# A change to a kernel

A Trainium2 kernel in raw Bass. Each change is traced through the code before it is run; then its result is given, and at the end why.

## The inputs

The reference program's inputs, by name, type and shape:

~~~text
L0_attn_a_x: float32 [2, 2048, 128]
L0_attn_a_Wq: float32 [128, 128]
L0_attn_a_bq: float32 [128]
L0_attn_a_Wk: float32 [128, 128]
L0_attn_a_bk: float32 [128]
L0_attn_a_Wv: float32 [128, 128]
L0_attn_a_bv: float32 [128]
L0_attn_a_Wo: float32 [128, 128]
L0_attn_a_bo: float32 [128]
L0_attn_b_W_up: float32 [128, 128]
L0_attn_b_W_v: float32 [128, 128]
L0_attn_b_W_proj: float32 [128, 128]
L0_attn_b_identity: float32 [128]
L0_attn_b_W_scan_raw: float32 [128, 128]
L0_ffn_Wg: float32 [128, 16]
L0_ffn_w1: float32 [16, 128, 512]
L0_ffn_w2: float32 [16, 512, 128]
~~~

## The kernel

This version passes the check below. Parts that the changes do not touch are left out, as marked.

~~~python
import concourse.bass as bass
from concourse import mybir
from contextlib import ExitStack
fp32 = mybir.dt.float32
bf16 = mybir.dt.bfloat16
i32 = mybir.dt.int32
ALU = mybir.AluOpType
ACT = mybir.ActivationFunctionType
AX = mybir.AxisListType
P = 128
B, T, D = 2, 2048, 128
N = B * T
H = 16
HD = D // H
NT = N // P
# ... lines 16 to 22 stand in the diff
    def then(self, instruction):
        self.n += 1
# ... lines 25 to 34 left out
def finish_stats(nc, steps, st, tmp, mean, var):
# ... lines 36 to 43 left out
    steps.then(nc.vector.scalar_tensor_tensor(out=var, in0=dd, scalar=0.25, in1=m2, op0=ALU.mult, op1=ALU.add))
def project(nc, c, x, Wq, bq, Wk, bk, Wv, bv, Wo, bo, Wscan, q_parts, k_parts):
    CH = 512
    NCH = N // CH
    TC = CH // P
    NB = NT // B
    with ExitStack() as cx:
        def sb(name, shape, dt=fp32):
            return cx.enter_context(nc.sbuf_tensor(name, shape, dt))
        def ps(name, shape=(P, CH)):
            return cx.enter_context(nc.psum_tensor(name, list(shape), fp32))
        sem = stage_semaphores(nc, cx, "project_")
# ... lines 56 to 75 left out
        w_loaded, b_loaded, made = sem("w_loaded"), sem("b_loaded"), sem("made")
# ... lines 77 to 88 left out
        def _(sp):
            for ch in range(NCH):
                sp.dma_start(c.X[:, ch * TC:(ch + 1) * TC, :], x_t[:, ch * TC:(ch + 1) * TC, :])\
                  .then_inc(x_loaded[ch // (NCH // B)], 16)
# ... lines 93 to 106 left out
            for k in range(4):
                sp.wait_ge(stored[k], 32 + 32 * (NCH // 4))
        @block.gpsimd
        def _(pool):
            for t, value in ((c.ident, 0.0), (c.ident_b, 0.0), (c.causal, 0.0), (c.select, 0.0),
                             (ones, 1.0)):
                nc.gpsimd.memset(t[:], value).then_inc(made, 1)
            pool.wait_ge(made, 5)
            for m in (c.ident, c.ident_b):
                nc.gpsimd.affine_select(out=m[:], in_=m[:], compare_op=ALU.not_equal, fill=1.0, base=0,
                                        pattern=[[-1, P]], channel_multiplier=1).then_inc(made, 1)
            def hide(rows, kind, half, base):
                step = 1 if kind else -1
                nc.gpsimd.affine_select(out=c.causal[rows, kind, half, :], in_=c.causal[rows, kind, half, :],
                                        compare_op=ALU.is_ge, fill=MASKED, base=step * -base, pattern=[[step, P]],
                                        channel_multiplier=-step).then_inc(made, 1)
# ... lines 123 to 125 left out
            pool.wait_ge(made, 11)
            nc.gpsimd.memset(c.causal[0:P // 2], 0.0).then_inc(made, 1)
            pool.wait_ge(made, 12)
# ... lines 129 to 131 left out
            for g in range(4):
                pool.wait_ge(made, 16 + g)
# ... lines 134 to 155 left out
        def _(dve):
            dve.sem_inc(v_done, 2)
            steps = Steps(dve, stat_steps)
# ... lines 159 to 198 left out
            nc.vector.tensor_copy(c.S[:, 1, :], psT[0][:, 0:D]).then_inc(norm_dve, 1)
            dve.wait_ge(norm_dve, 3)
        @block.scalar
        def _(act):
# ... lines 203 to 214 left out
            with act.Fori(0, NCH // 4) as it:
                for k in range(4):
# ... lines 217 to 219 left out
                    nc.scalar.activation(xnT[u][:], psT[u][:], ACT.Copy).then_inc(xT_copied, 1)
# ... lines 221 to 229 left out
        def _(pe):
# ... lines 231 to 235 left out
            pe.wait_ge(made, 7)
# ... lines 237 to 263 left out
            pe.wait_ge(xT_copied, NCH + 2)
            nc.tensor.transpose(psT[0][:, 0:D], c.S[:, 0, :], c.ident[:]).then_inc(norm_pe, 1)
def constants(nc, cx, c):
    def sb(name, shape, dt=fp32):
        return cx.enter_context(nc.sbuf_tensor(name, shape, dt))
    c.ident = sb("ident", [P, P])
    c.ident_b = sb("ident_b", [P, P], bf16)
    c.X = sb("X", [P, NT, D])
    c.S = sb("S_pair", [P, 2, D])
def attention_tensors(nc, cx, c):
    def sb(name, shape, dt=fp32):
        return cx.enter_context(nc.sbuf_tensor(name, shape, dt))
# ... lines 276 to 282 left out
def attend(nc, c, q_parts, k_parts, max_dram):
    NH = B * H
    NQ = T // P
    G = 4
# ... lines 287 to 294 left out
    GP = G // 2
    DIAGONALS = ((4,), (2, 2), (1, 1, 2), (1, 1, 1, 1))
    STEPS, MAXES = [], []
    for g in range(G):
        kts, diagonal_kts = list(range(4 * g)), list(range(4 * g, 4 * g + 4))
        tiles = [(i, ck) for ck in range(g) for i in range(4 * g, 4 * g + 4)]
        diagonal_tiles = [(i, g) for i in range(4 * g + 3, 4 * g - 1, -1)]
        for count in DIAGONALS[g]:
            for own, below, order in ((kts, diagonal_kts, STEPS), (tiles, diagonal_tiles, MAXES)):
                batch = [own.pop(0) for _ in range(4 - count)] + [below.pop(0) for _ in range(count)]
                order += [(g, kt) for kt in batch] if order is STEPS else batch
    NS = len(STEPS)
    NBATCH = NS // 4
    MIDDLE = 2
    GROUP_END = {g: sum(4 * f + 4 for f in range(g + 1)) // 4 - 1 for g in range(G)}
# ... lines 310 to 317 stand in the diff
    with ExitStack() as cx:
        def sb(name, shape, dt=fp32):
            return cx.enter_context(nc.sbuf_tensor(name, shape, dt))
        def ps(name, shape=(P, 512), dt=fp32):
            return cx.enter_context(nc.psum_tensor(name, list(shape), dt))
        sem = stage_semaphores(nc, cx, "attend_")
# ... lines 324 to 331 left out
        max_rows = [sb(f"max_rows{f}", [NQ, P], bf16) for f in range(2)]
        O_sb = [sb(f"O_sb{u}", [P, QW]) for u in range(2)]
# ... lines 334 to 344 stand in the diff
        ps_misc = ps("ps_misc")
        comb3 = ps_misc[:, 0:NQ * VW].rearrange("p (i w) -> p i w", w=VW)
        comb5 = ps_misc[:, 0:NQ * VW].rearrange("p (g o t w) -> p g o t w", g=GP, o=2, w=VW)
        newton_ps = ps_misc[:, 256:512]
# ... lines 349 to 352 left out
        ones_loaded, made, v_staged = sem("ones_loaded"), sem("made"), sem("v_staged")
        max_scored, max_reduced = sem("max_scored"), sem("max_reduced")
        neg_max_steps = sem("neg_max_steps")
        rows_in_psum = sem("rows_in_psum")
# ... lines 357 to 363 stand in the diff
            section(0, 0, 0, 0, True, True)
            with engine.Fori(0, (NH - 2) // UNROLL) as it:
                for u in range(1, UNROLL + 1):
                    section(it * UNROLL + u, it * 2 + u // R, u % R, u % 2, True, True)
            section(NH - 1, (NH - 1) // R, (NH - 1) % R, (NH - 1) % 2, True, False)
# ... lines 369 to 372 left out
        def preceding(j, r):
            return (j - 1, R - 1) if r == 0 else (j, r - 1)
# ... lines 375 to 387 stand in the diff
                rows, cols = bass.ds(s % H * HD, HD), bass.ds(s // H * T, T)
                for stack, parts, order in ((Q[r], q_parts, (0, 0, 0, 1, 1, 2)), (K[r], k_parts, (0, 1, 2, 0, 1, 0))):
                    for row, a in enumerate(order):
                        sp.dma_start(stack[p * HALF + row * HD:p * HALF + (row + 1) * HD, :], parts[a, rows, cols])\
                          .then_inc(stacks_loaded[r], 16)
            def place_max_rows(s, j, r, p, f):
                if f:
                    sp.wait_ge(misc_read, reads(s, "rows1") + 1)
                else:
                    sp.wait_ge(misc_read, reads(s - 1, "rows0") + 1)
# ... lines 398 to 402 left out
            def section(s, j, r, p):
                place_max_rows(s, j, r, p, 1)
                if not isinstance(s, int) or s < NH - 2:
                    sp.wait_ge(scored, s * NS)
# ... lines 407 to 411 left out
            sp.wait_ge(made, FILLED)
# ... lines 413 to 419 left out
            with sp.Fori(0, (NH - 2) // UNROLL - 1) as it:
                for u in range(1, UNROLL + 1):
                    section(it * UNROLL + u, it * 2 + u // R, u % R, u % 2)
            for s in range(NH - 1 - UNROLL, NH):
                section(s, s // R, s % R, s % 2)
        @block.gpsimd
        def _(pool):
            n = 0
            for t, value in [(t, 0.0) for t in Vp] + [(t, LEAST) for t in chunk_max] + [(probs0, 0.0), (ones_row, 1.0)]:
                nc.gpsimd.memset(t[:], value).then_inc(made, 1)
                n += 1
# ... lines 431 to 438 stand in the diff
            def section(s, j, r, p, exp, nxt):
                if nxt:
                    h, b = (s + 1) % H, (s + 1) // H
# ... lines 442 to 452 stand in the diff
            dve.sem_inc(max_reduced, AHEAD)
            dve.wait_ge(made, MADE)
            def negate_maxima(s, r, f):
                half = neg_max_b[r][:, f]
                nc.vector.tensor_reduce(neg_max[r][:, f, :], chunk_max[r][:, f * NQ // 2:(f + 1) * NQ // 2, :],
                                        axis=AX.X, op=ALU.max, negate=True).then_inc(neg_max_steps, 1)
# ... lines 459 to 463 left out
            def normalise(s):
                dve.wait_ge(combined, s * GP)
                nc.vector.reciprocal(inv[:], comb3[:, :, HD]).then_inc(inv_done, 1)
                dve.wait_ge(inv_done, s)
# ... lines 468 to 478 stand in the diff
                for k, (i, ck) in enumerate(MAXES if nxt else []):
                    dve.wait_ge(max_scored, (s + 1) * NS + (k + 1))
                    scores, out = ps_max[(k + r1) % R], chunk_max[r1][:, i, ck:ck + 1]
                    w = QW if ck < i // 4 else (i % 4 + 1) * P
                    nc.vector.tensor_reduce(out, scores[:, 0:w], axis=AX.X, op=ALU.max).then_inc(max_reduced, 1)
# ... lines 484 to 499 stand in the diff
        @block.scalar
        def _(act):
            act.wait_ge(made, FILLED)
            def copy_rows(s, j, r, f):
                act.wait_ge(rows_in_psum, s * 2 + (f + 1))
                wait(act, max_rows_stored[f], s * 16)
                nc.scalar.activation(max_rows[f][:], rows_ps, ACT.Copy).then_inc(misc_read, 1)
            def copy_groups(s, gp):
                batches = s * NBATCH + (GROUP_END[2 * gp + 1] + 1)
                act.wait_ge(pv_done, batches)
                wait(act, combined, s * GP + (gp - 1))
# ... lines 511 to 517 stand in the diff
                    wait(act, pv_done, s * NBATCH + (1 - NBATCH if n == 0 else n - 3 if n <= 3 else n - 2))
                    for q in range(4):
                        k = 4 * n + q
                        g, kt = STEPS[k]
                        q0 = max(0, kt - 4 * g) * P
# ... lines 523 to 537 stand in the diff
                            copy_groups(s - 1, GP - 1)
                    if n == GROUP_END[1] + 1:
                        copy_groups(s, 0)
            sections(act, section)
            copy_groups(NH - 1, GP - 1)
        @block.tensor
        def _(pe):
            pe.wait_ge(made, MADE)
# ... lines 546 to 578 left out
            def scores(s, j, r, p, k, exp, nxt):
                j1, r1 = following(j, r)
                diagonal = STEPS[k][1] >= 4 * STEPS[k][0]
                if exp:
# ... lines 583 to 588 left out
                    wait(pe, exp_done, s * NS + (k - 2))
                if nxt:
                    if k == 0:
                        pe.wait_ge(stacks_loaded[r1], j1 * 192 + 192)
                    pe.wait_ge(max_reduced, (s + 1) * NS + (AHEAD + k - 2))
# ... lines 594 to 602 left out
            def products(s, r, n):
                pe.wait_ge(exp_done, s * NS + 4 * (n + 1))
# ... lines 605 to 608 left out
                first, last_batch = (any(STEPS[4 * n + q][1] == kt for q in range(4)) for kt in (0, 4 * g + 3))
                if first and not odd:
                    wait(pe, o_copied, s * GP + g // 2)
                cols = slice(0, 32) if odd else slice(VW, VW + 32)
                for q in range(4):
                    kt = STEPS[4 * n + q][1]
                    q0 = max(0, kt - 4 * g) * P if n else 0
                    src = probs[:, n % 3 * 4 + q, q0:] if n else probs0[:, q, :]
# ... lines 617 to 639 stand in the diff
                    misc("rows1")
                    turn_rows(s, r, 1)
                    if not first:
# ... lines 643 to 674 stand in the diff
    with ExitStack() as cx:
        sem = stage_semaphores(nc, cx, "project_out_")
# ... lines 677 to 682 left out
        def _(pe):
# ... lines 684 to 704 left out
        def _(act):
            for ch in range(NCH):
# ... lines 707 to 709 left out
                nc.scalar.activation(aT[ch % 2][:], psT[ch % 2][:], ACT.Copy).then_inc(aT_copied, 1)
        @block.vector
        def _(dve):
            for ch in range(NCH):
                dve.wait_ge(y_in_psum, ch + 1)
# ... lines 715 to 725 stand in the diff
    S2 = CAP // P
    FT = F // P
    JH = J // 2
    HALF_STEPS = 15
    with ExitStack() as cx:
        def sb(n, shape, dt=fp32):
            return cx.enter_context(nc.sbuf_tensor(f"{name}_{n}", shape, dt))
        def ps(n, shape):
            return cx.enter_context(nc.psum_tensor(f"{name}_{n}", shape, fp32))
        sem = stage_semaphores(nc, cx, f"{name}_")
        X = c.X
        Wg_sb = sb("Wg", [P, E_])
# ... lines 738 to 751 left out
        earlier = [sb(f"earlier{h}", [P, E_, (h + 1) * JH]) for h in range(2)]
# ... lines 753 to 759 left out
        w1_sb = sb("w1", [P, E_, F])
        w2_sb = sb("w2", [P, E_, FT, D])
# ... lines 762 to 767 left out
        psH = [ps(f"psH{u}", [P, 1024]) for u in range(2)]
# ... lines 769 to 771 left out
        wg_loaded, made, blanked, blank_made = (sem(n) for n in ("wg_loaded", "made", "blanked", "blank_made"))
        stats, steps_done, std_done = sem("stats"), sem("steps"), sem("std_done")
        xs_in_psum, xsT_copied, logits_in_psum = (sem(n) for n in ("xs_in_psum", "xsT_copied", "logits_in_psum"))
        xs_ready, rows_copied, exp_done, counts_in_psum, counted = (
            sem(n) for n in ("xs_ready", "rows_copied", "exp_done", "counts_in_psum", "counted"))
        slots_ready, scattered = sem("slots_ready"), sem("scattered")
        w_loaded, d_loaded = sem("w_loaded"), sem("d_loaded")
# ... lines 779 to 784 stand in the diff
            sp.dma_start(Wg_sb[:], Wg).then_inc(wg_loaded, 16)
            for e in range(0, E_, 2):
                sp.dma_start(w1_sb[:, e:e + 2, :], w1[e:e + 2, :, :].rearrange("e m f -> m e f")).then_inc(w_loaded, 16)
                sp.dma_start(w2_sb[:, e:e + 2, :, :].rearrange("p e f m -> p (e f) m"),
                             w2[e:e + 2, :, :].rearrange("e (f p) m -> p (e f) m", p=P)).then_inc(w_loaded, 16)
                if e == 0:
                    sp.wait_ge(blank_made, 2)
                    sp.dma_start(dispatched[0:N, :].rearrange("(p j) w -> p j w", j=J), blank[:]).then_inc(blanked, 16)
                    sp.dma_start(routed[0:N, :].rearrange("(p j) w -> p j w", j=J), blank[:, :, 0:D])\
                      .then_inc(blanked, 16)
            sp.wait_ge(scattered, 16 * J)
            for e in range(0, E_, 2):
                if e:
                    sp.wait_ge(d_loaded, e // 2 * 16)
                sp.dma_start(d_sb[:, e * S2:(e + 2) * S2, :],
                             dispatched[e * CAP:(e + 2) * CAP, :].rearrange("(s p) w -> p s w", p=P)).then_inc(d_loaded, 16)
        @block.gpsimd
        def _(pool):
            nc.gpsimd.memset(blank[:], 0.0).then_inc(blank_made, 1)
            for t in restart:
                nc.gpsimd.memset(t[:], 1.0).then_inc(made, 1)
            nc.gpsimd.memset(up_to[:], 1.0).then_inc(made, 1)
            nc.gpsimd.memset(ones[:], 1.0).then_inc(made, 1)
            nc.gpsimd.memset(onehot[:, 0, :], 0.0).then_inc(made, 1)
            nc.gpsimd.iota(weight[:], pattern=[[0, J], [-1, E_]], base=E_, channel_multiplier=0,
# ... lines 810 to 815 stand in the diff
                           allow_small_or_imprecise_dtypes=True).then_inc(blank_made, 1)
            for t in restart:
                nc.gpsimd.memset(t[:, :, 0:1], 0.0).then_inc(made, 1)
            nc.gpsimd.affine_select(out=up_to[:], in_=up_to[:], compare_op=ALU.is_ge, fill=0.0, base=0,
                                    pattern=[[1, P]], channel_multiplier=-1).then_inc(made, 1)
            pool.wait_ge(blanked, 32)
            for half in range(2):
                pool.wait_ge(rows_copied, (half + 1) * NCH // 2)
                pool.wait_ge(slots_ready, 3 * (half + 1))
                for j in range(half * JH, (half + 1) * JH):
                    pool.indirect_dma_start(dispatched, bass.IndirectOffsetOnAxis(ap=slot_i[:, j:j + 1], axis=0),
# ... lines 827 to 836 left out
        def _(dve):
            steps = Steps(dve, steps_done)
            for j in range(J):
                nc.vector.bn_stats(st[:, j:j + 1, :], X[:, j:j + 1, :]).then_inc(stats, 1)
# ... lines 841 to 844 left out
            def normalise(half):
                for ch in range(half * NCH // 2, (half + 1) * NCH // 2):
# ... lines 847 to 849 left out
                    for i in range(TC):
                        j = ch * TC + i
                        nc.vector.tensor_scalar(xs[ch % 4][:, i, :], X[:, j, :], mean[:, j:j + 1], rstd[:, j:j + 1],
                                                ALU.subtract, ALU.mult).then_inc(xs_ready, 1)
            def route(half):
                tiles = slice(half * JH, (half + 1) * JH)
                per_token = [P, JH, E_]
                dve.wait_ge(logits_in_psum, (half + 1) * NCH // 2)
# ... lines 858 to 860 left out
                nc.vector.tensor_tensor(expd[:, tiles], logits[half], best_b, ALU.subtract).then_inc(slots_ready, 1)
# ... lines 862 to 878 left out
                steps.then(nc.vector.tensor_scalar(first_slot, rank[:, tiles], -float(CAP), float(E_ * CAP - 1), ALU.mult,
                                                   ALU.add))
                steps.then(nc.vector.tensor_tensor(slot, first_slot, loc1, ALU.add))
                steps.then(nc.vector.tensor_tensor(diff, slot, trash, ALU.subtract))
                steps.then(nc.vector.tensor_tensor(slot, diff, valid, ALU.mult))
                steps.then(nc.vector.tensor_tensor(dest, slot, trash, ALU.add))
                nc.vector.tensor_copy(slot_i[:, tiles], dest).then_inc(slots_ready, 1)
                nc.vector.tensor_copy(rows[:, tiles, D], token[:, tiles])
                dve.wait_ge(exp_done, half + 1)
                steps.then(nc.vector.tensor_reduce(total, work[:, tiles], axis=AX.X, op=ALU.add))
                nc.vector.reciprocal(rows[:, tiles, D + 1], total).then_inc(slots_ready, 1)
                assert steps.n == 5 + (half + 1) * HALF_STEPS
            dve.wait_ge(made, 10)
            normalise(0)
# ... lines 893 to 898 stand in the diff
                if e >= 2:
                    dve.wait_ge(y_sent[u], e // 2 * 32)
                nc.vector.tensor_copy(to_row[u][:], d_sb[:, e * S2:(e + 1) * S2, D]).then_inc(ids_done, 1)
                dve.wait_ge(h_in_psum, e * 2 + 2)
                nc.vector.tensor_scalar(hT[u][:, FT // 2:, :].rearrange("p f s -> p (f s)"), psH[u][:, F:], 0.0, None,
                                        ALU.max).then_inc(h_dve, 1)
                dve.wait_ge(y_in_psum, e + 1)
                for s in range(S2):
                    nc.vector.tensor_scalar(y[u][:, s, :], psY[u][:, s * D:(s + 1) * D],
                                            d_sb[:, e * S2 + s, D + 1:D + 2], None, ALU.mult).then_inc(y_done, 1)
        @block.scalar
        def _(act):
            act.wait_ge(steps_done, 4)
            nc.scalar.activation(std[:], var[:], ACT.Sqrt).then_inc(std_done, 1)
            def copy_tokens(ch):
# ... lines 914 to 916 left out
                nc.scalar.activation(xsT[ch % 2][:], psH[ch % 2][:, 0:TC * P], ACT.Copy).then_inc(xsT_copied, 1)
                nc.scalar.activation(rows[:, ch * TC:(ch + 1) * TC, 0:D], xs[ch % 4][:], ACT.Copy)\
                  .then_inc(rows_copied, 1)
            def copy_totals(half):
                tiles = slice(half * JH, (half + 1) * JH)
                act.wait_ge(counts_in_psum, 2 * (half + 1))
                nc.scalar.activation(totals[half][:].rearrange("p e j -> p j e"),
                                     psD[0][:, 0:(half + 1) * JH * E_].rearrange("p (j e) -> p j e", e=E_),
                                     ACT.Copy).then_inc(counted, 1)
                act.wait_ge(slots_ready, 3 * half + 1)
                act.wait_ge(steps_done, 5 + half * HALF_STEPS + 4)
                nc.scalar.activation(work[:, tiles], expd[:, tiles], ACT.Exp).then_inc(exp_done, 1)
            for ch in range(NCH):
                copy_tokens(ch)
# ... lines 931 to 936 stand in the diff
                    act.wait_ge(h_in_psum, e * 2 - 2)
                nc.scalar.activation(dT[e % 2][:], psD[e % 2][:, 0:CAP], ACT.Copy).then_inc(d_copied, 1)
            copy_rows(0)
            copy_rows(1)
            for e in range(E_):
# ... lines 942 to 944 left out
                nc.scalar.activation(hT[e % 2][:, 0:FT // 2, :].rearrange("p f s -> p (f s)"), psH[e % 2][:, 0:F],
# ... lines 946 to 950 left out
        def _(pe):
            pe.wait_ge(wg_loaded, 16)
            def turn_tokens(ch):
                pe.wait_ge(xs_ready, (ch + 1) * TC)
                if ch >= 2:
                    pe.wait_ge(xsT_copied, ch - 1)
# ... lines 957 to 959 left out
            def gate(ch):
                pe.wait_ge(xsT_copied, ch + 1)
                half, first = ch // (NCH // 2), ch % (NCH // 2) * TC
# ... lines 963 to 973 left out
            pe.wait_ge(made, 10)
            turn_tokens(0)
            for ch in range(NCH):
                if ch + 1 < NCH:
                    turn_tokens(ch + 1)
                gate(ch)
                if ch == NCH - 3:
# ... lines 981 to 986 stand in the diff
                    pe.wait_ge(d_copied, e - 1)
                for s in range(S2):
                    last = nc.tensor.transpose(psD[e % 2][:, s * P:(s + 1) * P], d_sb[:, e * S2 + s, 0:D], c.ident[:])
                last.then_inc(d_in_psum, 1)
            def up(e):
# ... lines 992 to 995 left out
                for f in range(FT):
                    last = nc.tensor.matmul(psH[e % 2][:, f * CAP:(f + 1) * CAP], w1_sb[:, e, f * P:(f + 1) * P],
# ... lines 998 to 1022 left out
SC = 4
CW = N // SC // P
SHIFTS = [1 << k for k in range(T.bit_length() - 1)]
RMS_EPS = 1e-8
def scan_tensors(nc, cx, c):
    def sb(name, shape, dt=fp32):
        return cx.enter_context(nc.sbuf_tensor(name, shape, dt))
# ... lines 1030 to 1039 left out
def scan_inputs(nc, c, routed, W_up, W_v, W_proj, identity):
    with ExitStack() as cx:
        def sb(name, shape, dt=fp32):
            return cx.enter_context(nc.sbuf_tensor(name, shape, dt))
        def ps(name):
            return cx.enter_context(nc.psum_tensor(name, [P, CW * P], fp32))
        sem = stage_semaphores(nc, cx, "scan_inputs_")
# ... lines 1047 to 1062 left out
        def _(sp):
            for ch in range(SC):
                sp.dma_start(c.L[ch][:], token_rows(routed, ch)).then_inc(loaded[ch], 16)
# ... lines 1066 to 1071 left out
        def _(pool):
            for ch in range(SC):
                pool.wait_ge(loaded[ch], 16)
                nc.gpsimd.tensor_tensor(c.X2[:, ch], c.X2[:, ch], c.L[ch][:], ALU.add).then_inc(summed, 1)
        @block.vector
        def _(dve):
# ... lines 1078 to 1080 left out
            tiles = c.X
            for ch in range(SC):
                dve.wait_ge(summed, ch + 1)
                for j in range(CW):
                    i = ch * CW + j
                    nc.vector.bn_stats(st[:, i:i + 1, :], tiles[:, i:i + 1, :]).then_inc(stats, 1)
# ... lines 1087 to 1108 left out
        def _(act):
# ... lines 1110 to 1123 left out
        def _(pe):
# ... lines 1125 to 1148 left out
def scan(nc, c):
    LA, LW, CE = LANES, W_LANE, CW * D
    NS = len(SHIFTS)
    G = NS * SC
# ... lines 1153 to 1156 left out
    with ExitStack() as cx:
        def sb(name, shape, dt=fp32):
            return cx.enter_context(nc.sbuf_tensor(name, shape, dt))
        def ps(name, width):
            return cx.enter_context(nc.psum_tensor(name, [P, width], fp32))
        sem = stage_semaphores(nc, cx, "scan_")
# ... lines 1163 to 1194 left out
        def wait(engine, semaphore, value):
            if not isinstance(value, int) or value > 0:
                engine.wait_ge(semaphore, value)
# ... lines 1198 to 1200 left out
        def _(sp):
            def shift_in(ch, shift):
                left, own = c.L[ch], c.q[:, ch]
                first = ch % (SC // B) == 0
# ... lines 1205 to 1233 left out
        def _(pool):
# ... lines 1235 to 1243 left out
        def _(dve):
# ... lines 1245 to 1289 left out
        def _(act):
# ... lines 1291 to 1337 left out
        def _(pe):
            def section(g, s, ch, head):
# ... lines 1340 to 1374 left out
                if reached(g, 2):
                    pe.wait_ge(weighed, g * 2 - 2)
                    wait(pe, zT_copied, (g - 2) * 2)
# ... lines 1378 to 1386 left out
                if reached(g, 2):
                    wait(pe, x_new, g - 2)
# ... lines 1389 to 1392 left out
                if head:
                    for half in range(2):
                        wait(pe, weighed, g * 2 + (half - 1))
# ... lines 1396 to 1401 left out
def scan_outputs(nc, c):
    with ExitStack() as cx:
        def ps(name):
            return cx.enter_context(nc.psum_tensor(name, [P, CW * P], fp32))
        sem = stage_semaphores(nc, cx, "scan_outputs_")
# ... lines 1407 to 1412 left out
        def _(pool):
            for ch in range(SC):
                if ch >= 2:
                    pool.wait_ge(gT_in_psum, ch - 1)
                nc.gpsimd.tensor_tensor(c.U[ch % 2][:], c.q[:, ch], c.v2[:, ch], ALU.mult).then_inc(gated, 1)
        @block.tensor
        def _(pe):
# ... lines 1420 to 1434 left out
        def _(act):
            for ch in range(SC):
# ... lines 1437 to 1439 left out
                nc.scalar.activation(c.UT[ch % 2][:], psT[ch % 2][:], ACT.Copy).then_inc(gT_copied, 1)
        @block.vector
        def _(dve):
            for ch in range(SC):
                dve.wait_ge(y_in_psum, ch + 1)
                nc.vector.tensor_tensor(c.X2[:, ch].rearrange("p j d -> p (j d)"), psY[ch % 2][:],
                                        c.X2[:, ch].rearrange("p j d -> p (j d)"), ALU.add).then_inc(y_done, 1)
            dve.wait_ge(y_done, SC)
def final_sum(nc, c, routed, out):
    with ExitStack() as cx:
        r_sb = [cx.enter_context(nc.sbuf_tensor(f"r_last{ch}", [P, CW, D], fp32)) for ch in range(SC)]
        sem = stage_semaphores(nc, cx, "final_sum_")
# ... lines 1452 to 1455 left out
        def _(sp):
            for ch in range(SC):
                sp.dma_start(r_sb[ch][:], token_rows(routed, ch)).then_inc(loaded[ch], 16)
# ... lines 1459 to 1463 left out
        def _(dve):
# ... lines 1465 to 1468 left out
def hybrid_layer(nc, x, Wq, bq, Wk, bk, Wv, bv, Wo, bo, W_up, W_v, W_proj, identity, W_scan_raw, Wg, w1, w2, out):
# ... lines 1470 to 1472 left out
    dispatched = [nc.dram_tensor(f"dispatched{k}", [2 * N, ROW], fp32).ap() for k in range(2)]
    routed = [nc.dram_tensor(f"routed{k}", [2 * N, D], fp32).ap() for k in range(2)]
    class Shared:
        pass
    c = Shared()
    with ExitStack() as cx:
        constants(nc, cx, c)
        with ExitStack() as cx_attention:
            attention_tensors(nc, cx_attention, c)
# ... lines 1482 to 1494 stand in the diff
        "L0_attn_b_W_scan_raw", "L0_ffn_Wg", "L0_ffn_w1", "L0_ffn_w2"]
def kernel(**inputs):
# ... lines 1497 to 1512 left out
~~~

## The check

Each version is built for the chip and then run in the instruction-level simulator with its race detector on. The run must end, and the outputs must be finite and agree with the reference within bounds. A version can fail by a data race, a semaphore race, a deadlock, NaN or inf, wrong values, a read of memory that it has not written, or a refusal by the build. The simulator fills memory that was never written with NaN and refuses most reads of bytes that still belong to an earlier tile.

## Change 1, to the kernel above

~~~diff
--- before.py
+++ after.py
@@ -16,7 +16,10 @@
 EPS = 1e-5
 MASKED = -1e30
 LEAST = -3e38
-NEWTON = (15 / 8, -10 / 8, 3 / 8)
+SPREAD = (3.4445, -4.7750, 2.0315)
+SETTLE = (15 / 8, -10 / 8, 3 / 8)
+POLAR = [SPREAD] * 14 + [SETTLE] * 3
+POLAR_LEAD = POLAR_LAST = 5
 class Steps:
     def __init__(self, engine, semaphore, base=0):
         self.engine, self.semaphore, self.base, self.n = engine, semaphore, base, 0
@@ -310,8 +313,11 @@
     AHEAD = 16 * NS
     FILLED, MADE = 2 * R + 2, 3 * R + 3
     FIRST_MAXES = 12
-    TURN_SECOND, COMBINE_LAST, TURN_FIRST, COMBINE_FIRST = 2, 12, 20, 24
-    NEWTON_A, NEWTON_AA, NEWTON_X = 8, 16, 32
+    TURN_SECOND, TURN_FIRST = 2, 20
+    COMBINE_LAST, COMBINE_FIRST = (11, 16), (28, 32)
+    LEAD, LEAD_STEP = [("A", 0), ("AA", 3), ("X", 6)], 8
+    LAST, LAST_STEP = [("A", 0), ("AA", 1), ("X", 3)], 4
+    assert set(POLAR[:POLAR_LEAD + POLAR_LAST]) == {SPREAD}
     assert len(set(MAXES)) == NS and all(i < NQ // 2 for i, ck in MAXES[:FIRST_MAXES])
     assert all((kt >= 4 * g) == (ck == i // 4) and (kt < 4 * g or kt - 4 * g == 3 - i % 4)
                for (g, kt), (i, ck) in zip(STEPS, MAXES))
@@ -334,11 +340,9 @@
         inv = sb("inv", [P, NQ])
         ones_row = sb("ones_row", [2, T], bf16)
         A = sb("A_newton", [P, D])
-        A_b = sb("A_b", [P, D])
         Z = sb("Z_newton", [P, D])
         Y = sb("Y_newton", [P, D])
         a_ident = sb("a_ident", [P, D])
-        b_tile = sb("b_tile", [P, D])
         ps_max = [ps(f"ps_max{u}") for u in range(R)]
         ps_s = [ps(f"ps_s{u}") for u in range(R)]
         ps_o = ps("ps_o")
@@ -357,7 +361,7 @@
         scored, exp_done, pv_done, o_copied = sem("scored"), sem("exp_done"), sem("pv_done"), sem("o_copied")
         combined, inv_done = sem("combined"), sem("inv_done")
         misc_read = sem("misc_read")
-        newton_mm, newton_pool = sem("newton_mm"), sem("newton_pool")
+        polar_mm, polar_z = sem("polar_mm"), sem("polar_z")
         block = cx.enter_context(nc.Block())
         def sections(engine, section):
             section(-1, -1, 2, 1, False, True)
@@ -375,13 +379,22 @@
         def wait(engine, semaphore, value):
             if not isinstance(value, int) or value > 0:
                 engine.wait_ge(semaphore, value)
+        LEAD_AT = {LEAD_STEP * i + at: (i, name) for i in range(POLAR_LEAD) for name, at in LEAD}
+        LEAD_EVENTS = [f"{name}{i}" for k, (i, name) in sorted(LEAD_AT.items())]
+        LEAD_EVENTS.insert(sum(k <= TURN_FIRST for k in LEAD_AT), "rows0")
+        LEAD_READS = len(LEAD_EVENTS)
+        LAST_AT = {COMBINE_LAST[1] + 2 + LAST_STEP * i + at: (i, name) for i in range(POLAR_LAST) for name, at in LAST}
+        LAST_EVENTS = [f"{name}{i}" for k, (i, name) in sorted(LAST_AT.items())]
+        assert len(LEAD_AT) == 3 * POLAR_LEAD and len(LAST_AT) == 3 * POLAR_LAST and max(LAST_AT) < NS
         def reads(s, name, nxt=True):
             if not isinstance(s, int) or s > 0:
-                order = ["rows1", "A", "comb", "Y", "rows0", "X", "end"]
+                order = ["rows1", "comb", "rows0", "end"]
                 if not nxt:
-                    order.remove("rows0")
-                return s * 6 + order.index(name)
-            return ["rows0 of head 0", "rows1", "A", "Y", "rows0", "X", "end"].index(name) if s == 0 else 0
+                    order = ["rows1", "comb"] + LAST_EVENTS + ["end"]
+                return s * 3 + LEAD_READS - 1 + order.index(name)
+            if s == 0:
+                return LEAD_READS + ["rows1", "rows0", "end"].index(name)
+            return LEAD_EVENTS.index(name)
         @block.sync
         def _(sp):
             def load(s, j, r, p):
@@ -431,8 +444,7 @@
             pool.wait_ge(made, n)
             for t in Vp:
                 nc.gpsimd.memset(t[:, :, VW + HD:VW + HD + 1], 1.0).then_inc(made, 1)
-            nc.gpsimd.memset(b_tile[:], NEWTON[1])
-            nc.gpsimd.tensor_scalar(a_ident[:], c.ident[:], NEWTON[0], None, ALU.mult).then_inc(made, 1)
+            nc.gpsimd.tensor_scalar(a_ident[:], c.ident[:], SPREAD[0], None, ALU.mult).then_inc(made, 1)
             pool.wait_ge(made, n + R + 1)
             assert (n, n + R + 1) == (FILLED, MADE)
             nc.gpsimd.tensor_tensor(c.X[:], c.X[:], c.bo_rows[:].unsqueeze(1).broadcast_to([P, NT, D]), ALU.add)
@@ -442,11 +454,6 @@
                     wait(pool, pv_done, (s - 1) * NBATCH + 1)
                     nc.gpsimd.tensor_copy(Vp[(r + 1) % R][:, :, VW:VW + HD], c.V[:, bass.ds(h, 1), bass.ds(b * 4, 4), :, :]
                                           .rearrange("p h c i d -> p (h c i) d")).then_inc(v_staged, 1)
-                if exp:
-                    pool.wait_ge(misc_read, reads(s, "A") + 1)
-                    nc.gpsimd.tensor_tensor(A_b[:], A[:], b_tile[:], ALU.mult).then_inc(newton_pool, 1)
-                    pool.wait_ge(newton_pool, s * 2 + 1)
-                    nc.gpsimd.tensor_tensor(Z[:], A_b[:], a_ident[:], ALU.add).then_inc(newton_pool, 1)
             sections(pool, section)
         @block.vector
         def _(dve):
@@ -468,11 +475,23 @@
                 nc.vector.tensor_tensor(c.A_out[:, :, bass.ds(s - 1, 1), :].rearrange("p i s d -> p i (s d)"),
                                         comb3[:, :, 0:HD], inv[:].unsqueeze(2).broadcast_to([P, NQ, HD]), ALU.mult)\
                   .then_inc(misc_read, 1)
-            def newton(s):
-                dve.wait_ge(newton_mm, s * 3 + 2)
-                dve.wait_ge(newton_pool, s * 2 + 2)
-                nc.vector.scalar_tensor_tensor(out=Y[:], in0=newton_ps[:, 0:D], scalar=NEWTON[2], in1=Z[:],
-                                               op0=ALU.mult, op1=ALU.add).then_inc(misc_read, 1)
+            def polar(s, i, name, nxt):
+                first = 0 if nxt else POLAR_LEAD
+                if name == "A":
+                    if not nxt:
+                        dve.wait_ge(polar_mm, (first + i) * 3 + 1)
+                        nc.vector.tensor_copy(A[:], newton_ps[:, 0:D]).then_inc(misc_read, 1)
+                    dve.wait_ge(misc_read, reads(s, f"A{i}", nxt) + 1)
+                    nc.vector.scalar_tensor_tensor(out=Z[:], in0=A[:], scalar=SPREAD[1], in1=a_ident[:], op0=ALU.mult,
+                                                   op1=ALU.add).then_inc(polar_z, 1)
+                if name == "AA":
+                    dve.wait_ge(polar_mm, (first + i) * 3 + 2)
+                    dve.wait_ge(polar_z, first + i + 1)
+                    nc.vector.scalar_tensor_tensor(out=Y[:], in0=newton_ps[:, 0:D], scalar=SPREAD[2], in1=Z[:],
+                                                   op0=ALU.mult, op1=ALU.add).then_inc(misc_read, 1)
+                if name == "X" and not nxt:
+                    dve.wait_ge(polar_mm, (first + i) * 3 + 3)
+                    nc.vector.tensor_copy(c.S[:].rearrange("p a d -> p (a d)"), newton_ps).then_inc(misc_read, 1)
             def section(s, j, r, p, exp, nxt):
                 first = isinstance(s, int) and s <= 0
                 r1 = (r + 1) % R
@@ -484,16 +503,17 @@
                     if k == FIRST_MAXES - 1:
                         dve.wait_ge(max_reduced, (s + 1) * NS + (AHEAD + k + 1))
                         negate_maxima(s + 1, r1, 0)
-                    if k == COMBINE_LAST + 2 and exp and not first:
+                    if k == COMBINE_LAST[1] + 1 and exp and not first:
                         normalise(s)
-                    if k == NEWTON_AA + 1 and exp:
-                        newton(s)
+                    if not exp and k - 1 in LEAD_AT:
+                        polar(s, *LEAD_AT[k - 1], True)
                 if nxt:
                     dve.wait_ge(max_reduced, (s + 1) * NS + (AHEAD + NS))
                     negate_maxima(s + 1, r1, 1)
                 else:
                     normalise(s)
-                    newton(s)
+                    for k, (i, name) in sorted(LAST_AT.items()):
+                        polar(s, i, name, False)
             sections(dve, section)
             normalise(NH)
             dve.wait_ge(misc_read, reads(NH - 1, "end", False) + 1)
@@ -511,7 +531,18 @@
                 nc.scalar.activation(O_sb[gp][:], ps_o[:], ACT.Copy).then_inc(o_copied, 1)
             def section(s, j, r, p, exp, nxt):
                 if not exp:
-                    copy_rows(0, 0, 0, 0)
+                    for k in range(NS):
+                        if k in LEAD_AT:
+                            i, name = LEAD_AT[k]
+                            if name == "A":
+                                act.wait_ge(polar_mm, i * 3 + 1)
+                                nc.scalar.activation(A[:], newton_ps[:, 0:D], ACT.Copy).then_inc(misc_read, 1)
+                            if name == "X":
+                                act.wait_ge(polar_mm, i * 3 + 3)
+                                nc.scalar.activation(c.S[:].rearrange("p a d -> p (a d)"), newton_ps, ACT.Copy)\
+                                  .then_inc(misc_read, 1)
+                        if k == TURN_FIRST:
+                            copy_rows(0, 0, 0, 0)
                     return
                 first = isinstance(s, int) and s == 0
                 for n in range(NBATCH):
@@ -523,15 +554,8 @@
                         dst = (probs0[:, q, q0:] if n == 0 else probs[:, n % 3 * 4 + q, q0:])
                         act.wait_ge(scored, s * NS + (k + 1))
                         nc.scalar.activation(dst, ps_s[(k + r) % R][:, q0:], ACT.Exp, scale=SCALE).then_inc(exp_done, 1)
-                        if k == NEWTON_A:
-                            act.wait_ge(newton_mm, s * 3 + 1)
-                            nc.scalar.activation(A[:], newton_ps[:, 0:D], ACT.Copy).then_inc(misc_read, 1)
                         if k == TURN_FIRST + 1 and nxt:
                             copy_rows(s + 1, *following(j, r), 0)
-                        if k == NEWTON_X + 1:
-                            act.wait_ge(newton_mm, s * 3 + 3)
-                            nc.scalar.activation(c.S[:].rearrange("p a d -> p (a d)"), newton_ps, ACT.Copy)\
-                              .then_inc(misc_read, 1)
                     if n == 0:
                         copy_rows(s, j, r, 1)
                         if not first:
@@ -617,23 +641,37 @@
                     last = nc.tensor.matmul(ps_o[32 * q:32 * q + 32, q0:], Vp[r][:, kt, cols], src,
                                             start=first and not odd, stop=last_batch and odd)
                 last.then_inc(pv_done, 1)
-            def combine(s, gp):
+            def combine(s, gp, tiles):
                 pe.wait_ge(o_copied, s * GP + (gp + 1))
-                for t in range(4):
+                for t in tiles:
                     last = nc.tensor.matmul(comb5[:, gp, :, t, :], O_sb[gp][:, t * P:(t + 1) * P],
                                             c.select[:].rearrange("p (o w) -> p o w", o=2), start=True, stop=True)
-                last.then_inc(combined, 1)
+                if t == 3:
+                    last.then_inc(combined, 1)
             def turn_rows(s, r, f):
                 pe.wait_ge(neg_max_steps, s * 6 + 3 * (f + 1))
                 nc.tensor.transpose(rows_ps, neg_max_b[r][:, f].rearrange("p a i -> p (a i)"), c.ident_b[:])\
                   .then_inc(rows_in_psum, 1)
+            def polar(s, i, name, nxt):
+                wait(pe, misc_read, reads(s, f"{name}{i}", nxt))
+                if name == "A":
+                    nc.tensor.matmul(newton_ps[:, 0:D], c.S[:, 0, :], c.S[:, 0, :], start=True, stop=True)\
+                      .then_inc(polar_mm, 1)
+                if name == "AA":
+                    nc.tensor.matmul(newton_ps[:, 0:D], A[:], A[:], start=True, stop=True).then_inc(polar_mm, 1)
+                if name == "X":
+                    nc.tensor.matmul(newton_ps[:, 0:D], c.S[:, 1, :], Y[:], start=True, stop=True)
+                    nc.tensor.matmul(newton_ps[:, D:], Y[:], c.S[:, 1, :], start=True, stop=True).then_inc(polar_mm, 1)
             def between(s, j, r, k, exp, nxt):
                 first = isinstance(s, int) and s == 0
                 j1, r1 = following(j, r)
                 def misc(name):
                     wait(pe, misc_read, reads(s, name, nxt))
                 if not exp:
+                    if k in LEAD_AT:
+                        polar(s, *LEAD_AT[k], True)
                     if k == TURN_FIRST:
+                        misc("rows0")
                         turn_rows(0, 0, 0)
                     return
                 if k == TURN_SECOND:
@@ -643,32 +681,28 @@
                         products(s - 1, (r - 1) % R, NBATCH - 1)
                 elif k % 4 == MIDDLE:
                     products(s, r, k // 4 - 1)
-                if k == NEWTON_A:
-                    misc("A")
-                    nc.tensor.matmul(newton_ps[:, 0:D], c.S[:, 0, :], c.S[:, 0, :], start=True, stop=True)\
-                      .then_inc(newton_mm, 1)
-                if k == COMBINE_LAST and not first:
+                if k in COMBINE_LAST and not first:
                     misc("comb")
-                    combine(s - 1, GP - 1)
-                if k == NEWTON_AA:
-                    misc("Y")
-                    nc.tensor.matmul(newton_ps[:, 0:D], A[:], A[:], start=True, stop=True).then_inc(newton_mm, 1)
+                    combine(s - 1, GP - 1, range(0, 2) if k == COMBINE_LAST[0] else range(2, 4))
                 if k == TURN_FIRST and nxt:
                     misc("rows0")
                     turn_rows(s + 1, r1, 0)
-                if k == COMBINE_FIRST:
-                    misc("X")
-                    combine(s, 0)
-                if k == NEWTON_X:
-                    nc.tensor.matmul(newton_ps[:, 0:D], c.S[:, 1, :], Y[:], start=True, stop=True)
-                    nc.tensor.matmul(newton_ps[:, D:], Y[:], c.S[:, 1, :], start=True, stop=True).then_inc(newton_mm, 1)
+                if k in COMBINE_FIRST:
+                    if nxt:
+                        misc("end")
+                    else:
+                        wait(pe, misc_read, reads(s, LAST_AT[min(x for x in LAST_AT if x >= k)][1]
+                                                  + str(LAST_AT[min(x for x in LAST_AT if x >= k)][0]), nxt))
+                    combine(s, 0, range(0, 2) if k == COMBINE_FIRST[0] else range(2, 4))
+                if not nxt and k in LAST_AT:
+                    polar(s, *LAST_AT[k], nxt)
             def section(s, j, r, p, exp, nxt):
                 for k in range(NS):
                     scores(s, j, r, p, k, exp, nxt)
                     between(s, j, r, k, exp, nxt)
             sections(pe, section)
             products(NH - 1, (NH - 1) % R, NBATCH - 1)
-            combine(NH - 1, GP - 1)
+            combine(NH - 1, GP - 1, range(4))
 def project_out(nc, c):
     TC = 4
     NCH = NT // TC
@@ -715,11 +749,54 @@
                 x = c.X[:, ch * TC:(ch + 1) * TC, :].rearrange("p i d -> p (i d)")
                 nc.vector.tensor_tensor(x, psY[ch % 2][:], x, ALU.add).then_inc(y_done, 1)
             dve.wait_ge(y_done, NCH)
+class Polar:
+    def __init__(self, nc, c, sb, sem, steps, banks):
+        self.nc, self.c, self.steps = nc, c, steps
+        self.A, self.Y, self.Z = (sb(n, [P, D]) for n in ("A_polar", "Y_polar", "Z_polar"))
+        self.scaled_ident = {step: sb(f"ident_{n}", [P, D]) for step, n in ((SPREAD, "spread"), (SETTLE, "settle"))}
+        self.ps_A, self.ps_AA, self.ps_X, self.ps_XT = (bank[:, 0:D] for bank in banks)
+        (self.made, self.A_in_psum, self.A_read, self.AA_in_psum, self.Y_done, self.X_in_psum, self.S_copied,
+         self.ST_copied) = (sem(n) for n in ("polar_made", "A_in_psum", "A_read", "AA_in_psum", "Y_done", "X_in_psum",
+                                             "S_copied", "ST_copied"))
+    def on_gpsimd(self, pool):
+        for step, t in self.scaled_ident.items():
+            self.nc.gpsimd.tensor_scalar(t[:], self.c.ident[:], step[0], None, ALU.mult).then_inc(self.made, 1)
+    def on_vector(self, dve, i):
+        vector, (_, b, a2) = self.nc.vector, self.steps[i]
+        dve.wait_ge(self.made, 2)
+        dve.wait_ge(self.A_in_psum, i + 1)
+        vector.tensor_copy(self.A[:], self.ps_A).then_inc(self.A_read, 1)
+        vector.scalar_tensor_tensor(out=self.Z[:], in0=self.ps_A, scalar=b, in1=self.scaled_ident[self.steps[i]][:],
+                                    op0=ALU.mult, op1=ALU.add).then_inc(self.A_read, 1)
+        dve.wait_ge(self.AA_in_psum, i + 1)
+        dve.wait_ge(self.A_read, 2 * i + 2)
+        vector.scalar_tensor_tensor(out=self.Y[:], in0=self.ps_AA, scalar=a2, in1=self.Z[:], op0=ALU.mult, op1=ALU.add)\
+              .then_inc(self.Y_done, 1)
+        dve.wait_ge(self.X_in_psum, 2 * i + 1)
+        vector.tensor_copy(self.c.S[:, 0, :], self.ps_X).then_inc(self.S_copied, 1)
+    def on_scalar(self, act, i):
+        act.wait_ge(self.X_in_psum, 2 * i + 2)
+        self.nc.scalar.activation(self.c.S[:, 1, :], self.ps_XT, ACT.Copy).then_inc(self.ST_copied, 1)
+    def on_tensor(self, pe, i):
+        tensor, S, S_T = self.nc.tensor, self.c.S[:, 0, :], self.c.S[:, 1, :]
+        if i:
+            pe.wait_ge(self.S_copied, i)
+        tensor.matmul(self.ps_A, S, S, start=True, stop=True).then_inc(self.A_in_psum, 1)
+        pe.wait_ge(self.A_read, 2 * i + 1)
+        tensor.matmul(self.ps_AA, self.A[:], self.A[:], start=True, stop=True).then_inc(self.AA_in_psum, 1)
+        pe.wait_ge(self.Y_done, i + 1)
+        if i:
+            pe.wait_ge(self.ST_copied, i)
+        tensor.matmul(self.ps_X, S_T, self.Y[:], start=True, stop=True).then_inc(self.X_in_psum, 1)
+        tensor.matmul(self.ps_XT, self.Y[:], S_T, start=True, stop=True).then_inc(self.X_in_psum, 1)
+    def tensor_done(self, pe):
+        pe.wait_ge(self.S_copied, len(self.steps))
+        pe.wait_ge(self.ST_copied, len(self.steps))
 E_ = 16
 F = 512
 CAP = (N + E_ - 1) // E_
 ROW = D + 2
-def moe(nc, c, name, Wg, w1, w2, dispatched, routed):
+def moe(nc, c, name, Wg, w1, w2, dispatched, routed, polar_steps):
     J = NT
     TC = 4
     NCH = J // TC
@@ -779,6 +856,7 @@
         d_in_psum, d_copied, h_in_psum, h_act, h_dve, y_in_psum, y_done, ids_done = (
             sem(n) for n in ("d_in_psum", "d_copied", "h_in_psum", "h_act", "h_dve", "y_in_psum", "y_done", "ids_done"))
         y_sent = [sem(f"y_sent{u}") for u in range(2)]
+        polar = Polar(nc, c, sb, sem, polar_steps, [psH[0][:, 0:512], psH[0][:, 512:], psH[1][:, 0:512], psH[1][:, 512:]])
         block = cx.enter_context(nc.Block())
         @block.sync
         def _(sp):
@@ -810,6 +888,8 @@
                            allow_small_or_imprecise_dtypes=True).then_inc(made, 1)
             nc.gpsimd.iota(token[:], pattern=[[P, J]], base=0, channel_multiplier=1,
                            allow_small_or_imprecise_dtypes=True).then_inc(made, 1)
+            if polar_steps:
+                polar.on_gpsimd(pool)
             pool.wait_ge(blank_made, 1)
             pool.wait_ge(made, 7)
             nc.gpsimd.iota(blank[:, :, D:D + 1], pattern=[[1, J]], base=N, channel_multiplier=J,
@@ -893,6 +973,8 @@
             normalise(1)
             route(0)
             route(1)
+            for i in range(len(polar_steps)):
+                polar.on_vector(dve, i)
             for e in range(E_):
                 u = e % 2
                 dve.wait_ge(d_loaded, (e // 2 + 1) * 16)
@@ -931,6 +1013,8 @@
                 if ch == NCH - 2:
                     copy_totals(0)
             copy_totals(1)
+            for i in range(len(polar_steps)):
+                polar.on_scalar(act, i)
             def copy_rows(e):
                 act.wait_ge(d_in_psum, e + 1)
                 if e >= 2:
@@ -981,6 +1065,11 @@
                     count(0)
             count(1)
             pe.wait_ge(steps_done, 5 + HALF_STEPS + 7)
+            if polar_steps:
+                pe.wait_ge(xsT_copied, NCH)
+                for i in range(len(polar_steps)):
+                    polar.on_tensor(pe, i)
+                polar.tensor_done(pe)
             def turn(e):
                 pe.wait_ge(d_loaded, (e // 2 + 1) * 16)
                 if e >= 2:
@@ -1482,13 +1571,13 @@
             project(nc, c, x, Wq, bq, Wk, bk, Wv, bv, Wo, bo, W_scan_raw, q_parts, k_parts)
             attend(nc, c, q_parts, k_parts, max_dram)
             project_out(nc, c)
-        moe(nc, c, "m0", Wg, w1, w2, dispatched[0], routed[0])
+        moe(nc, c, "m0", Wg, w1, w2, dispatched[0], routed[0], POLAR[POLAR_LEAD + POLAR_LAST:])
         with ExitStack() as cx_scan:
             scan_tensors(nc, cx_scan, c)
             scan_inputs(nc, c, routed[0][0:N, :], W_up, W_v, W_proj, identity)
             scan(nc, c)
             scan_outputs(nc, c)
-        moe(nc, c, "m1", Wg, w1, w2, dispatched[1], routed[1])
+        moe(nc, c, "m1", Wg, w1, w2, dispatched[1], routed[1], [])
         final_sum(nc, c, routed[1][0:N, :], out)
 _INS = ["L0_attn_a_x", "L0_attn_a_Wq", "L0_attn_a_bq", "L0_attn_a_Wk", "L0_attn_a_bk", "L0_attn_a_Wv", "L0_attn_a_bv",
         "L0_attn_a_Wo", "L0_attn_a_bo", "L0_attn_b_W_up", "L0_attn_b_W_v", "L0_attn_b_W_proj", "L0_attn_b_identity",
~~~

### Trace

1. The diff, in order.
 - Constants: `POLAR` is 17 steps, 14 `SPREAD` then 3 `SETTLE`. Five run in attend's head section (LEAD), five in its last section (LAST), seven in `moe` m0.
 - attend: `A_b` and `b_tile` go. `newton_mm`/`newton_pool` become `polar_mm`/`polar_z`, and `reads` is recounted.
 - gpsimd loses the Z computation; vector gains `polar`; scalar copies A and S only in section -1.
 - tensor: each `combine` is split into two halves, and `polar` is placed by `LEAD_AT`/`LAST_AT`.
 - moe: class `Polar` gets five [P, D] SBUF tiles, eight semaphores and the four banks of `psH`.

2. The tables. STEPS has 4+8+12+16 = 40 entries, so NS = 40 and NBATCH = 10. `LEAD_AT` keys run 0, 3, 6, 8, 11, ... 38. Eight keys are at most 20, so "rows0" takes index 8 of 16 events and `LEAD_READS` = 16. `LAST_AT` keys are 18+4i+{0,1,3}: 18, 19, 21, 22, ... 37. All 15 are distinct and below 40, so the assert holds.

3. Does `reads` agree with the real increments of `misc_read`? Section -1 makes 16. Section 0 makes rows1 and rows0: 16, 17, end 18. For s = 1 the formula gives 3+15 = 18, then comb 19, rows0 20, end 21. Section 31 starts at 93+15 = 108, matching 16+2+30*3. Its rows1 is 108, comb 109, A0 110, ... X4 124, end 125. A symbolic s equal to 0 asked for "rows0" gives 17, the same as the integer branch. The counts close.

4. Section -1, data. PE issues A0 at k=0; ACT waits `polar_mm` 1 and copies A (`misc_read` 1). DVE waits 1 and makes Z (`polar_z` 1). PE at k=3 waits 1 and issues AA0; DVE waits `polar_mm` 2 and `polar_z` 1, then writes Y (2). PE at k=6 waits 2 and issues X0; ACT copies S (3); A1 waits 3. The overwrites of A, Y and Z sit behind this chain. `a_ident` is covered by `dve.wait_ge(made, MADE)`.

5. Section -1, can it lock? DVE handles event k-1 after its reduction k. For PE at k=20, "rows0" waits for 8, which includes Y2. DVE makes Y2 after reduction 20, which needs scores(20), issued before `between(20)`. ACT then copies rows (9), and X2 at k=22 waits for 9. The last event is 38 and DVE's k reaches 39. No cycle appears.

6. Middle section s. rows1 comes at k=2. The `combine(s - 1, GP - 1, ...)` halves at 11 and 16 wait on "comb". `normalise(s)` sits at DVE k=17 with `combined` 2s, produced at PE k=16 before scores(17). rows0 at 20 waits for that read; the halves at 28 and 32 wait on "end". Only `t == 3` increments `combined`, so its count stays two per section. `copy_groups(s, 0)` needs 2s-1, already given by the section before. This closes.

7. Section 31. DVE has no reductions, so it runs `normalise(31)` and then the 15 polar events. PE waits 110 before A0, after the comb read. `polar_mm` continues from 15 and `polar_z` from 5, as `first = POLAR_LEAD` supplies. The half at k=28 waits for the value of X2, so the read of AA2 is over; the one at 32 likewise waits for the read of AA3. Columns `0:NQ * VW` and `256:512` are separate views of `ps_misc`, but PE does not write that bank while DVE reads it.

8. After k=37: what guards the bank when X4 is read? PE issues X4 into `newton_ps`. DVE waits `polar_mm` 30 and runs `nc.vector.tensor_copy(c.S[:].rearrange("p a d -> p (a d)"), newton_ps)`. PE goes on through scores 38 and 39, `products(NH - 1, ...)`, then `combine(NH - 1, GP - 1, range(4))`, writing `comb5` in the same [P, 512] fp32 bank. That combine waits only on `pe.wait_ge(o_copied, s * GP + (gp + 1))`, that is 64.

9. Could `o_copied` 64 imply the DVE read by another route? It comes from ACT's `copy_groups(31, 1)`, which waits on `pv_done` 320 and `combined` 62; the latter was reached at k=16. ACT's exps wait on `scored`. `products` shows `exp_done` and possibly `o_copied`. None depends on DVE after event X4. PE's last visible wait on `misc_read` is X4's own 124, not 125. The old code had ACT make this S copy before its final O copy, in ACT's own queue, so `o_copied` covered it; moving the copy to DVE removed that cover. Lines 605 to 608 are left out and belong to `products`; no wait there is assumed.

10. Does disjointness of columns excuse it? The Trainium skill (PSUM page) says that a TensorE write and a VectorE read in one bank and quadrant collide even at disjoint columns, and that guarding is by bank and quadrant. In time the S copy probably ends before two exps, a product batch and the O copy have run, but that is distance, not an order.

11. moe m0. PE waits `xsT_copied` NCH before it takes over `psH`. ps_A, ps_AA, ps_X and ps_XT each have a whole bank. DVE waits `A_read` 2i+2 before Y, so Z is complete. `S_copied` i and `ST_copied` i precede the next uses of S and S_T. ACT writes S_T only at `X_in_psum` 2i+2, after both matmuls. `tensor_done` closes the reads before `up` reuses the banks.

12. moe order and operands. ACT's `copy_totals(1)` precedes its polar loop, so DVE's `route(1)` gets `exp_done`. `POLAR[10:]` has four SPREAD and three SETTLE, both with scaled identities made under `polar_made` 2. Each DVE instruction has at most one PSUM tensor input. For m1 the step list is empty and nothing is emitted. Five tiles add 2.5 KiB per partition; the total cannot be formed.

13. Values: the SETTLE coefficients sum to 1 and its map converges cubically near 1; fourteen SPREAD steps amplify small singular values by up to about 3.4 each. No numerical failure follows.

14. Weighing: the counts, waits and moe handover close. The one open place is the last combine against DVE's copy of X4 in `ps_misc`, a bank pair that no printed semaphore orders. A detector that judges PSUM by bank and ordering should report it; one that needs overlap in time or in bytes would let it through. The forecast is a data race there, with real doubt.

Verdict before the run: it fails with a data race (chance of passing: 45 in 100).

### Result

The version failed with a data race.

~~~text
PsumBankConflict: PSUM bank conflict (core 0): PE WRITE(ps_misc) and the earlier DVE READ(ps_misc) both use PSUM bank 7, partitions 0-31, and nothing orders them: the earlier instruction is DVE instruction #1665 and engine PE is only synchronized with DVE instructions through #1664.
Prior Instruction I-3092 : DVE TensorCopy wait:S[attend_polar_mm]>=30 out=[dt.float32@S_pair_set:[[256, 128], [1, 256]]] in=[dt.float32@ps_misc_set+256:[[512, 128], [1, 256]]]  update:S[attend_misc_read]++1
Current Instruction I-8288 :  PE Matmult wait:S[attend_o_copied]>=64 out=[dt.float32@ps_misc_set+72:[[512, 128], [36, 2], [1, 9]]] in=[dt.float32@select_set:[[18, 128], [1, 18]], dt.float32@O_sb1_set:[[512, 128], [1, 128]]] start_tensor_calc=True stop_tensor_calc=True tile_size=(128, 128) tile_position=(0, 0) 
~~~

## Trying a fix

Steps 8 and 9 found this fault. DVE #1665 is the X4 copy that waits for `polar_mm` 30; the PE write at `ps_misc`+72 is the last `combine`, which waits only for `o_copied` 64. A wait for `misc_read` 125, the "end" count, supplies the missing order.

~~~diff
--- before.py
+++ after.py
@@ -703,4 +703,5 @@
             sections(pe, section)
             products(NH - 1, (NH - 1) % R, NBATCH - 1)
+            pe.wait_ge(misc_read, reads(NH - 1, "end", False))
             combine(NH - 1, GP - 1, range(4))
 def project_out(nc, c):
~~~

The count is 108 + 17 = 125, which DVE's X4 copy itself reaches. That copy needs only `polar_mm` 30, issued by PE earlier, so no cycle arises. The remaining increment, to 126, comes from `normalise(NH)`, which waits for the combine and hence follows the new wait. No space is added. The remaining risk is a fault in `moe` or in left-out lines that the first report hid. Chance of passing: 88 in 100.

The patched version passed the check.

The pass confirms that the missing order was the only fault the check reports; the patched version was not run on a chip. The wait cures the fault, since the count it asks for is reached by DVE's X4 copy itself. The printed code shows no second place to mend: the halves at k=28 and k=32 already wait on `misc_read`.

## Why change 1 failed

The deciding rule goes by bank and 32-partition quadrant, whatever the columns; it is in the message and on the Trainium skill's PSUM page. Before the change ACT copied S ahead of its final O copy, so `o_copied` covered the read. That page says overlap in time raises `PSUM_COLLISION` and damages reads. The missing order is real on a chip; whether the two would overlap there is not run.

The trace in hindsight. The forecast was right, by the real cause. Steps 8 and 9 decided it, and step 10 rightly refused disjoint columns as an excuse.

Step 7 is false in "PE does not write that bank while DVE reads it": nothing enforces it for X4's read and the last combine; step 8 corrects this. Step 1 is false in "each `combine` is split into two halves": the last one, after the sections, stays whole with `range(4)`, as step 8 quotes. The counts recompute.

The result settles step 14's doubt: the detector judges bank and order, not bytes. It also settles the left-out lines in `products` of step 9: they bring no later DVE synchronization. The pass of the patched version shows that this report hid no second fault that the check finds, in `moe` or elsewhere.

To carry over. When the read of a PSUM bank moves to another engine, follow every later access of that bank by a different engine, also past the end of the loop, and find a wait or a chain of waits that orders it after the moved read; a later semaphore of the old engine no longer implies this by that engine's queue order alone, and disjoint columns do not excuse it.
